# Mixture-of-experts block loop: when region tails are stored, and how the packed expert word reaches the next trip

A Trainium2 kernel in raw Bass, reviewed for correctness before it was run.

## The reference

~~~python
import numpy as np
import jax
import jax.numpy as jnp
def _softmax(x, axis=-1):
    return jax.nn.softmax(x, axis=axis)
def _gelu(x):
    return jax.nn.gelu(x, approximate=True)
def _silu(x):
    return jax.nn.silu(x)
def _sigmoid(x):
    return jax.nn.sigmoid(x)
def _layernorm(x, axis=-1, eps=1e-05):
    m = jnp.mean(x, axis=axis, keepdims=True)
    v = jnp.var(x, axis=axis, keepdims=True)
    return (x - m) / jnp.sqrt(v + eps)
def _scatter_add(tgt, idx, src, axis=0):
    return tgt.at[idx].add(src)
def _segment_sum(src, seg, n):
    return jax.ops.segment_sum(src, seg, n)
kernel_name = 'mk_metaformer_d2_conv_nchw512_r4_e0ccdc'
def setup_inputs(seed: int=0):
    np.random.seed(seed)
    _w = jnp.asarray
    def _rec_inputs():
        import jax
        import jax.numpy as jnp
        _gk = jax.random.key(seed)
        x = -0.0001329 + 0.9999 * jax.random.normal(jax.random.fold_in(_gk, 1), (16, 128, 24, 24), jnp.float32)
        return x
    x = _rec_inputs()
    def _L0_conv_setup():
        import jax, jax.numpy as jnp
        import numpy as np
        from jax import lax
        DW_HASH_CH = 1337
        DW_HASH_KH = 7919
        DW_HASH_KW = 2971
        DW_HASH_LAYER = 104729
        SIGN_HASH_A = 4099
        SIGN_HASH_B = 6151
        SIGN_HASH_C = 14887
        CHANNELS = 128
        KH, KW = (7, 7)
        CODEBOOK_SIZE = 1024
        LAYER_ID = 3
        STRIDE = (1, 1)
        PADDING = ((3, 3), (3, 3))
        def _hash_tables():
            ch = np.arange(CHANNELS).reshape(CHANNELS, 1, 1)
            kh = np.arange(KH).reshape(1, KH, 1)
            kw = np.arange(KW).reshape(1, 1, KW)
            idx = (ch * DW_HASH_CH + kh * DW_HASH_KH + kw * DW_HASH_KW + LAYER_ID * DW_HASH_LAYER) % CODEBOOK_SIZE
            bits = (ch * SIGN_HASH_A + kh * SIGN_HASH_B + kw * SIGN_HASH_C + LAYER_ID * (SIGN_HASH_A + 29)) % 2
            signs = bits.astype(np.float32) * 2.0 - 1.0
            return (jnp.asarray(idx), jnp.asarray(signs))
        _IDX, _SIGNS = _hash_tables()
        key = jax.random.key(seed)
        k1, k2 = jax.random.split(key)
        x = jax.random.normal(k1, (16, CHANNELS, 24, 24), dtype=jnp.float32)
        codebook = jax.random.normal(k2, (CODEBOOK_SIZE,), dtype=jnp.float32) * 0.01
        bias = jnp.zeros((CHANNELS,), dtype=jnp.float32)
        return {'x': x, 'codebook': codebook, 'bias': bias}
    _L0_conv_all = _L0_conv_setup()
    _L0_conv_in = {k: v for k, v in _L0_conv_all.items() if k in ('codebook', 'bias')}
    del _L0_conv_all
    def _L0_ffn_setup():
        import jax, jax.numpy as jnp
        import numpy as np
        D_MODEL = 128
        D_FF = 512
        NUM_EXPERTS = 8
        TOP_K = 2
        key = jax.random.key(seed)
        k_x, k_g, k_w1, k_w2 = jax.random.split(key, 4)
        x = jax.random.normal(k_x, (8, 1024, D_MODEL), dtype=jnp.float32)
        Wg = jax.random.normal(k_g, (D_MODEL, NUM_EXPERTS), dtype=jnp.float32) * (1.0 / np.sqrt(D_MODEL))
        W1 = jax.random.normal(k_w1, (NUM_EXPERTS, D_MODEL, D_FF), dtype=jnp.float32) * (1.0 / np.sqrt(D_MODEL))
        W2 = jax.random.normal(k_w2, (NUM_EXPERTS, D_FF, D_MODEL), dtype=jnp.float32) * (1.0 / np.sqrt(D_FF))
        return {'x': x, 'Wg': Wg, 'W1': W1, 'W2': W2}
    _L0_ffn_all = _L0_ffn_setup()
    _L0_ffn_in = {k: v for k, v in _L0_ffn_all.items() if k in ('Wg', 'W1', 'W2')}
    del _L0_ffn_all
    def _L1_conv_setup():
        import jax, jax.numpy as jnp
        from jax import lax
        import numpy as np
        UP = 2
        DOWN = 2
        PADDING = (11, 10, 11, 10)
        GAIN = float(np.sqrt(2.0))
        SLOPE = 0.2
        CLAMP = 256.0
        UP_TAPS = 12
        IN_CUTOFF = 8.0
        OUT_CUTOFF = 8.0
        IN_HALF_WIDTH = 6.0
        OUT_HALF_WIDTH = 6.0
        TEMP_FS = 32.0
        def _design_lowpass(numtaps, cutoff, width, fs):
            nyq = fs / 2.0
            atten = 2.285 * (numtaps - 1) * np.pi * (width / nyq) + 7.95
            if atten > 50.0:
                beta = 0.1102 * (atten - 8.7)
            elif atten > 21.0:
                beta = 0.5842 * (atten - 21.0) ** 0.4 + 0.07886 * (atten - 21.0)
            else:
                beta = 0.0
            m = np.arange(numtaps) - (numtaps - 1) / 2.0
            c = cutoff / nyq
            h = c * np.sinc(c * m)
            h = h * np.kaiser(numtaps, beta)
            h = h / np.sum(h)
            return h.astype(np.float32)
        def _upfirdn2d_sep(x, f, up, down, pad, gain):
            N, C, H, W = x.shape
            fr = f[::-1].astype(x.dtype)
            kH = fr.reshape(1, 1, -1, 1)
            kW = fr.reshape(1, 1, 1, -1)
            px0, px1, py0, py1 = pad
            xr = x.reshape(N * C, 1, H, W)
            xr = lax.conv_general_dilated(xr, kH, window_strides=(down, 1), padding=((py0, py1 + up - 1), (0, 0)), lhs_dilation=(up, 1))
            xr = lax.conv_general_dilated(xr, kW, window_strides=(1, down), padding=((0, 0), (px0, px1 + up - 1)), lhs_dilation=(1, up))
            Ho, Wo = (xr.shape[2], xr.shape[3])
            return xr.reshape(N, C, Ho, Wo) * gain
        key = jax.random.key(seed)
        k1, k2 = jax.random.split(key)
        x = jax.random.normal(k1, (8, 128, 16, 16), dtype=jnp.float32)
        bias = jax.random.normal(k2, (128,), dtype=jnp.float32) * 0.1
        up_filter = jnp.asarray(_design_lowpass(UP_TAPS, IN_CUTOFF, IN_HALF_WIDTH * 2, TEMP_FS))
        down_filter = jnp.asarray(_design_lowpass(UP_TAPS, OUT_CUTOFF, OUT_HALF_WIDTH * 2, TEMP_FS))
        return {'x': x, 'bias': bias, 'up_filter': up_filter, 'down_filter': down_filter}
    _L1_conv_all = _L1_conv_setup()
    _L1_conv_in = {k: v for k, v in _L1_conv_all.items() if k in ('bias', 'up_filter', 'down_filter')}
    del _L1_conv_all
    def _L1_ffn_setup():
        import jax, jax.numpy as jnp
        import numpy as np
        TOP_K = 2
        key = jax.random.key(seed)
        k0, k1, k2, k3, k4 = jax.random.split(key, 5)
        B, S, D, F, E = (1, 512, 128, 256, 8)
        scale = 0.02
        hidden_states = jax.random.normal(k0, (B, S, D), dtype=jnp.float32)
        router_w = jax.random.normal(k1, (D, E), dtype=jnp.float32) * scale
        w1 = jax.random.normal(k2, (E, D, F), dtype=jnp.float32) * scale
        w2 = jax.random.normal(k3, (E, F, D), dtype=jnp.float32) * scale
        w3 = jax.random.normal(k4, (E, D, F), dtype=jnp.float32) * scale
        return {'hidden_states': hidden_states, 'router_w': router_w, 'w1': w1, 'w2': w2, 'w3': w3}
    _L1_ffn_all = _L1_ffn_setup()
    _L1_ffn_in = {k: v for k, v in _L1_ffn_all.items() if k in ('router_w', 'w1', 'w2', 'w3')}
    del _L1_ffn_all
    return {'x': x, 'L0_conv_codebook': _L0_conv_in['codebook'], 'L0_conv_bias': _L0_conv_in['bias'], 'L0_ffn_Wg': _L0_ffn_in['Wg'], 'L0_ffn_W1': _L0_ffn_in['W1'], 'L0_ffn_W2': _L0_ffn_in['W2'], 'L1_conv_bias': _L1_conv_in['bias'], 'L1_conv_up_filter': _L1_conv_in['up_filter'], 'L1_conv_down_filter': _L1_conv_in['down_filter'], 'L1_ffn_router_w': _L1_ffn_in['router_w'], 'L1_ffn_w1': _L1_ffn_in['w1'], 'L1_ffn_w2': _L1_ffn_in['w2'], 'L1_ffn_w3': _L1_ffn_in['w3']}
def reference(x, L0_conv_codebook, L0_conv_bias, L0_ffn_Wg, L0_ffn_W1, L0_ffn_W2, L1_conv_bias, L1_conv_up_filter, L1_conv_down_filter, L1_ffn_router_w, L1_ffn_w1, L1_ffn_w2, L1_ffn_w3):
    import jax
    import jax.numpy as jnp
    def _L0_conv_ref(x, codebook, bias):
        import jax, jax.numpy as jnp
        import numpy as np
        from jax import lax
        DW_HASH_CH = 1337
        DW_HASH_KH = 7919
        DW_HASH_KW = 2971
        DW_HASH_LAYER = 104729
        SIGN_HASH_A = 4099
        SIGN_HASH_B = 6151
        SIGN_HASH_C = 14887
        CHANNELS = 128
        KH, KW = (7, 7)
        CODEBOOK_SIZE = 1024
        LAYER_ID = 3
        STRIDE = (1, 1)
        PADDING = ((3, 3), (3, 3))
        def _hash_tables():
            ch = np.arange(CHANNELS).reshape(CHANNELS, 1, 1)
            kh = np.arange(KH).reshape(1, KH, 1)
            kw = np.arange(KW).reshape(1, 1, KW)
            idx = (ch * DW_HASH_CH + kh * DW_HASH_KH + kw * DW_HASH_KW + LAYER_ID * DW_HASH_LAYER) % CODEBOOK_SIZE
            bits = (ch * SIGN_HASH_A + kh * SIGN_HASH_B + kw * SIGN_HASH_C + LAYER_ID * (SIGN_HASH_A + 29)) % 2
            signs = bits.astype(np.float32) * 2.0 - 1.0
            return (jnp.asarray(idx), jnp.asarray(signs))
        _IDX, _SIGNS = _hash_tables()
        weight = codebook[_IDX] * _SIGNS.astype(codebook.dtype)
        weight = weight[:, None, :, :]
        out = lax.conv_general_dilated(x, weight, window_strides=STRIDE, padding=PADDING, dimension_numbers=('NCHW', 'OIHW', 'NCHW'), feature_group_count=CHANNELS)
        return out + bias[None, :, None, None]
    def _L0_ffn_ref(x, Wg, W1, W2):
        import jax, jax.numpy as jnp
        import numpy as np
        D_MODEL = 128
        D_FF = 512
        NUM_EXPERTS = 8
        TOP_K = 2
        B, S, D = x.shape
        E = Wg.shape[-1]
        router_logits = jnp.einsum('bsd,de->bse', x, Wg)
        top_logits, top_idx = jax.lax.top_k(router_logits, TOP_K)
        top_w = jax.nn.softmax(top_logits, axis=-1)
        combine = jnp.sum(jax.nn.one_hot(top_idx, E, dtype=x.dtype) * top_w[..., None], axis=-2)
        xt = x.reshape(B * S, D)
        cw = combine.reshape(B * S, E)
        out = jnp.zeros_like(xt)
        for e in range(E):
            h = jax.nn.silu(xt @ W1[e]) @ W2[e]
            out = out + cw[:, e:e + 1] * h
        return out.reshape(B, S, D)
    def _L1_conv_ref(x, bias, up_filter, down_filter):
        import jax, jax.numpy as jnp
        from jax import lax
        import numpy as np
        UP = 2
        DOWN = 2
        PADDING = (11, 10, 11, 10)
        GAIN = float(np.sqrt(2.0))
        SLOPE = 0.2
        CLAMP = 256.0
        UP_TAPS = 12
        IN_CUTOFF = 8.0
        OUT_CUTOFF = 8.0
        IN_HALF_WIDTH = 6.0
        OUT_HALF_WIDTH = 6.0
        TEMP_FS = 32.0
        def _design_lowpass(numtaps, cutoff, width, fs):
            nyq = fs / 2.0
            atten = 2.285 * (numtaps - 1) * np.pi * (width / nyq) + 7.95
            if atten > 50.0:
                beta = 0.1102 * (atten - 8.7)
            elif atten > 21.0:
                beta = 0.5842 * (atten - 21.0) ** 0.4 + 0.07886 * (atten - 21.0)
            else:
                beta = 0.0
            m = np.arange(numtaps) - (numtaps - 1) / 2.0
            c = cutoff / nyq
            h = c * np.sinc(c * m)
            h = h * np.kaiser(numtaps, beta)
            h = h / np.sum(h)
            return h.astype(np.float32)
        def _upfirdn2d_sep(x, f, up, down, pad, gain):
            N, C, H, W = x.shape
            fr = f[::-1].astype(x.dtype)
            kH = fr.reshape(1, 1, -1, 1)
            kW = fr.reshape(1, 1, 1, -1)
            px0, px1, py0, py1 = pad
            xr = x.reshape(N * C, 1, H, W)
            xr = lax.conv_general_dilated(xr, kH, window_strides=(down, 1), padding=((py0, py1 + up - 1), (0, 0)), lhs_dilation=(up, 1))
            xr = lax.conv_general_dilated(xr, kW, window_strides=(1, down), padding=((0, 0), (px0, px1 + up - 1)), lhs_dilation=(1, up))
            Ho, Wo = (xr.shape[2], xr.shape[3])
            return xr.reshape(N, C, Ho, Wo) * gain
        y = _upfirdn2d_sep(x, up_filter, UP, 1, PADDING, float(UP * UP))
        y = y + bias[None, :, None, None]
        y = jnp.where(y >= 0, y, y * SLOPE) * GAIN
        y = jnp.clip(y, -CLAMP, CLAMP)
        y = _upfirdn2d_sep(y, down_filter, 1, DOWN, (0, 0, 0, 0), 1.0)
        return y
    def _L1_ffn_ref(hidden_states, router_w, w1, w2, w3):
        import jax, jax.numpy as jnp
        import numpy as np
        TOP_K = 2
        B, S, D = hidden_states.shape
        E = router_w.shape[1]
        x = hidden_states.reshape(-1, D)
        T = x.shape[0]
        router_logits = x @ router_w
        probs = jax.nn.softmax(router_logits.astype(jnp.float32), axis=-1)
        routing_weights, selected_experts = jax.lax.top_k(probs, TOP_K)
        routing_weights = routing_weights / routing_weights.sum(axis=-1, keepdims=True)
        routing_weights = routing_weights.astype(x.dtype)
        combine = jnp.zeros((T, E), dtype=x.dtype).at[jnp.arange(T)[:, None], selected_experts].add(routing_weights)
        gate = jax.nn.silu(jnp.einsum('td,edf->tef', x, w1))
        up = jnp.einsum('td,edf->tef', x, w3)
        h = gate * up * combine[:, :, None]
        out = jnp.einsum('tef,efd->td', h, w2)
        return out.reshape(B, S, D)
    def _gn(v, G=32, eps=1e-05):
        B_, C_, H_, W_ = v.shape
        g = v.reshape(B_, G, C_ // G, H_, W_)
        m = jnp.mean(g, axis=(2, 3, 4), keepdims=True)
        s = jnp.var(g, axis=(2, 3, 4), keepdims=True)
        return ((g - m) / jnp.sqrt(s + eps)).reshape(v.shape)
    def _ln_c(v, eps=1e-06):
        m = jnp.mean(v, axis=1, keepdims=True)
        s = jnp.var(v, axis=1, keepdims=True)
        return (v - m) / jnp.sqrt(s + eps)
    def _ln_t(v, eps=1e-05):
        m = jnp.mean(v, axis=-1, keepdims=True)
        s = jnp.var(v, axis=-1, keepdims=True)
        return (v - m) / jnp.sqrt(s + eps)
    def _to_tokens(v):
        B_, C_, H_, W_ = v.shape
        return v.reshape(B_, C_, H_ * W_).transpose(0, 2, 1)
    def _from_tokens(t, like):
        B_, C_, H_, W_ = like.shape
        return t.transpose(0, 2, 1).reshape(B_, C_, H_, W_)
    x = x + _L0_conv_ref(_ln_c(x), L0_conv_codebook, L0_conv_bias)
    t = _to_tokens(x)
    t = t + _L0_ffn_ref(_ln_t(t), L0_ffn_Wg, L0_ffn_W1, L0_ffn_W2)
    x = _from_tokens(t, x)
    x = x + _L1_conv_ref(_ln_c(x), L1_conv_bias, L1_conv_up_filter, L1_conv_down_filter)
    t = _to_tokens(x)
    t = t + _L1_ffn_ref(_ln_t(t), L1_ffn_router_w, L1_ffn_w1, L1_ffn_w2, L1_ffn_w3)
    x = _from_tokens(t, x)
    return x
_drawn_inputs = setup_inputs
def setup_inputs(seed=0):
    import zlib
    import numpy as np
    out = dict(_drawn_inputs(seed))
    spreads = {'L0_conv_bias': (0.0, 0.1)}
    factors = {'L1_ffn_router_w': 8.0, 'L1_ffn_w1': 8.0, 'L1_ffn_w2': 8.0, 'L1_ffn_w3': 8.0}
    for name, (base, spread) in spreads.items():
        noise = np.random.default_rng([zlib.crc32(name.encode()), seed]).standard_normal(out[name].shape)
        drawn = base * np.exp(spread * noise) if base else spread * noise
        out[name] = jnp.asarray(drawn.astype(out[name].dtype))
    for name, factor in factors.items():
        out[name] = (out[name] * factor).astype(out[name].dtype)
    return out
~~~

## The kernel before

This version passed the check below.

Parts that the change does not touch are left out, as marked.

~~~python
from contextlib import ExitStack, contextmanager
import numpy as np
import concourse.bass as bass
from concourse import mybir
F32 = mybir.dt.float32
F32R = mybir.dt.float32r
BF16 = mybir.dt.bfloat16
I32 = mybir.dt.int32
U32 = mybir.dt.uint32
ALU = mybir.AluOpType
ACT = mybir.ActivationFunctionType
AX = mybir.AxisListType
P = 128
IMAGES, SIDE = 16, 24
PIXELS = SIDE * SIDE
TOKENS = IMAGES * PIXELS
TILES = TOKENS // P
EXPERTS = 8
FF = 512
BLOCKS = 2 * TILES + EXPERTS
TABLE = BLOCKS + 8
REGION = TOKENS + P
SPARE = TABLE - 2 * TILES
PAY = 132
DEST, WEIGHT = P, P + 1
NORM_STEPS, PICK_STEPS, PLACE_STEPS = 3, 5, 4
CGS, CIN = 5, 26
CP = CGS * SIDE
LAST_CIN = P - CIN * (CGS - 1)
LAST_P = (CGS - 1) * SIDE
TAPS, HALO = 7, 3
WPAD = SIDE + 2 * HALO
NW = SIDE * IMAGES
KLEN = TAPS * CP
WRING, NRING = 4, 3
ROWS = 5
TPX = ROWS * SIDE
QT = 5
IG = 4
IMAGE_GROUPS = IMAGES // IG
GROUPS = IMAGE_GROUPS * QT
NC = IG * P
CHOICES = 2 * IG
ANSWERS = GROUPS * TPX * CHOICES
FIR = 12
UP = 58
PAIRS = UP // 2
PPX = 2 * UP
N_UP = 2 * ROWS + 4
N_DOWN = 2 * ROWS
GAIN = float(np.sqrt(2.0))
@contextmanager
def stage_semaphores(nc, prefix):
    taken = []
    def named(name):
        taken.append(nc.alloc_semaphore(name=prefix + name))
# ... lines 57 to 92 left out
def conv0_phase(nc, io, r, xs, x):
    with ExitStack() as ctx:
        sb = lambda n, s, d=F32: ctx.enter_context(nc.sbuf_tensor(n, s, d))
# ... lines 96 to 105 left out
        ps_stat = [ctx.enter_context(nc.psum_tensor(f"c0_ps{i}", [P, 512], F32)) for i in range(4)]
        ps = [ctx.enter_context(nc.psum_tensor(f"c0_acc{i}", [P, 512], F32)) for i in range(4)]
# ... lines 108 to 115 left out
        Q = NW // 4
# ... lines 117 to 145 left out
        def _(act):
# ... lines 147 to 152 left out
            act.dma_start(r.iota8[:].rearrange("p a e -> p (a e)"), io["iota8"]).then_inc(route_consts, 16)
            act.dma_start(r.blank[:].rearrange("p e c -> p (e c)"), io["blank"]).then_inc(route_consts, 16)
            act.dma_start(xs[EXPERTS * REGION:, :], io["blank_rows"]).then_inc(blank_in, 16)
            def square(q):
                act.wait_ge(centred, q + 1)
# ... lines 158 to 285 left out
class Routing:
    def __init__(self, nc, ctx):
        sb = lambda n, s, d=F32: ctx.enter_context(nc.sbuf_tensor(n, s, d))
# ... lines 289 to 302 left out
class ExpertWeights:
    def __init__(self, nc, ctx, layer):
        sb = lambda n, d=F32: ctx.enter_context(nc.sbuf_tensor(f"{n}_{layer}", [P, EXPERTS * FF], d))
        self.w1h, self.w1l, self.w2 = sb("w1h", F32R), sb("w1l", F32R), sb("w2")
        self.w1f = self.w1l[:].bitcast(F32)
def weights_load(wt, eng, io, layer, w_in):
    k2 = FF // P if layer == 0 else FF // P // 2
    eng.dma_start(wt.w1f, io[f"w1_{layer}"].rearrange("p e f -> p (e f)")).then_inc(w_in, 16)
    eng.dma_start(wt.w2[:].rearrange("p (e k) -> p e k", e=EXPERTS)[:, :, 0:k2 * P],
                  io[f"w2_{layer}"].rearrange("p e c d -> p e (c d)")).then_inc(w_in, 16)
class Norm:
    def __init__(self, nc, ctx, sem, name, eps):
        sb = lambda n, s: ctx.enter_context(nc.sbuf_tensor(f"{name}_{n}", s, F32))
# ... lines 316 to 356 left out
class Router:
    def __init__(self, nc, ctx, sem, r, layer, xs, one_table=True):
        sb = lambda n, s, d=F32: ctx.enter_context(nc.sbuf_tensor(f"r{layer}_{n}", s, d))
        ps = lambda n: ctx.enter_context(nc.psum_tensor(f"r{layer}_ps_{n}", [P, 512], F32))
# ... lines 361 to 453 left out
def route_ranks(ro, pe, ig, q, tb=None):
# ... lines 455 to 459 left out
    out = lambda t: ro.ps_rank[0:px, t * EXPERTS:IG * EXPERTS]
    nc.tensor.matmul(out(0), ro.r.before[0:px, 0:px], ro.picked[0:px].rearrange("p t e -> p (t e)"), start=True, stop=False)
    for t in range(IG - 1):
        nc.tensor.matmul(out(t + 1), ro.r.ones[0:px, 0:px],
                         ro.picked[0:px, t, :].unsqueeze(1).to_broadcast([px, IG - 1 - t, EXPERTS]), start=False, stop=False)
    nc.tensor.matmul(out(0), ro.r.ones[:, 0:px], ro.earlier[:].unsqueeze(1).to_broadcast([P, IG, EXPERTS]),
                     start=False, stop=True).then_inc(ro.rank_ready, 1)
def route_place(ro, dve, ig, q):
    nc, px, g = ro.nc, pixels(q), QT * ig + q
# ... lines 469 to 483 left out
def route_scatter(ro, pool, ig, q):
# ... lines 485 to 487 left out
    for t in range(IG):
        for k in range(2):
            c = 2 * t + k
            ro.nc.gpsimd.indirect_dma_start(ro.xs, bass.IndirectOffsetOnAxis(ap=ro.slot[0:px, q, c:c + 1], axis=0),
                                              ro.xn[0:px, q, k, t, :], None).then_inc(ro.scattered[q], 16)
def route_count_all(ro, pe):
# ... lines 494 to 496 left out
def route_make_table(ro, dve):
# ... lines 498 to 500 left out
    ch.after(nc.vector.tensor_copy(ro.count[:], ro.ps_rank[:, 0:EXPERTS]))
    nc.vector.tensor_tensor(ro.tail_i[:], ro.count[0:1], r.region[0:1, 0:EXPERTS], ALU.add).then_inc(ro.tail_ready, 1)
    ch.after(nc.vector.tensor_scalar(ro.nblk_i[:], ro.count[:], float(P - 1), None, ALU.add))
    ch.after(nc.vector.tensor_scalar(ro.nblk_i[:], ro.nblk_i[:], 7, None, ALU.arith_shift_right))
    ch.after(nc.vector.tensor_copy(ro.nblk[:], ro.nblk_i[:]))
    ch.after(nc.vector.tensor_copy(ro.upto[:, 0:1], ro.nblk[:, 0:1]))
    for e in range(1, EXPERTS):
        ch.after(nc.vector.tensor_tensor(ro.upto[:, e:e + 1], ro.upto[:, e - 1:e], ro.nblk[:, e:e + 1], ALU.add))
    wide = lambda v: v[0:1, :].unsqueeze(1).to_broadcast([1, TABLE, EXPERTS])
    block_no = r.block_no[:].unsqueeze(2).to_broadcast([1, TABLE, EXPERTS])
    ch.after(nc.vector.tensor_tensor(ro.passed[:], block_no, wide(ro.upto), ALU.is_ge))
# ... lines 512 to 516 left out
    ch.after(nc.vector.tensor_scalar(t_j[:], t_j[:], float(P), None, ALU.mult))
    ch.after(nc.vector.scalar_tensor_tensor(t_f[:], t_e[:], float(REGION), t_j[:], ALU.mult, ALU.add))
    nc.vector.tensor_copy(r.table[:, 0, :], t_f[:])
    ch.after(nc.vector.tensor_scalar(t_e[:], t_e[:], float(EXPERTS - 1), None, ALU.min))
    n, shift = TABLE, 1
    while shift < 8:
# ... lines 523 to 525 left out
        shift *= 2
    nc.vector.tensor_copy(r.table[:, 1, 0:n], t_e[:, 0:n])
FIRST_REST = (IMAGE_GROUPS - 2, 1)
class Tables:
    PART = 64
    REST = TABLE - PART
    PACKED = PART - (EXPERTS - 1)
    TABLE_END = TABLE - PACKED
    def __init__(self, nc, ctx, sem, ro, r, room):
        sb = lambda n, s, d=F32: ctx.enter_context(nc.sbuf_tensor(f"tables_{n}", s, d))
        self.nc, self.ro, self.r = nc, ro, r
        n, m = self.PART, self.TABLE_END
        self.part = (sb("wide", [1, n, EXPERTS], BF16), *(sb(k, [1, n])[:] for k in ("expert", "pack", "past", "past_e")))
        cut = lambda at, size: room[:, at:at + size]
        self.rest = (cut(0, m * EXPERTS).rearrange("p (t e) -> p t e", e=EXPERTS),
                     *(cut(m * (EXPERTS + k), m) for k in range(4)))
# ... lines 542 to 560 left out
def tables_passed(tb, dve, ch, scratch, size, at):
# ... lines 562 to 565 left out
    ch.after(tb.nc.vector.tensor_scalar(expert[:, at:at + size], past_e[:, 0:size], float(EXPERTS - 1), None, ALU.min))
def tables_rows(tb, dve, ch, scratch, size, first, n, begin, ready):
    nc, (wide, _, _, past, past_e) = tb.nc, scratch
    ch.after(nc.vector.tensor_tensor(wide[:, 0:size], wide[:, 0:size], n.unsqueeze(1).to_broadcast([1, size, EXPERTS]), ALU.mult))
    ch.after(nc.vector.tensor_reduce(past[:, 0:size], wide[:, 0:size], AX.X, ALU.add))
    ch.after(nc.vector.scalar_tensor_tensor(past[:, 0:size], past[:, 0:size], -1.0, tb.r.block_no[:, 0:size], ALU.mult, ALU.add))
    if begin is not None:
        ch.after(nc.vector.tensor_scalar(past[:, 0:size], past[:, 0:size], begin, None, ALU.add))
    ch.after(nc.vector.scalar_tensor_tensor(past[:, 0:size], past_e[:, 0:size], float(REGION // P), past[:, 0:size],
                                            ALU.mult, ALU.add))
    nc.vector.tensor_scalar(tb.r.table[:, 0, first:first + size], past[:, 0:size], float(P), None, ALU.mult).then_inc(ready, 1)
def tables_pack(tb, dve, ch, scratch, size, first, ready):
    nc, (_, expert, pack, _, _) = tb.nc, scratch
    n, shift, src = size, 1, expert
    while shift < 8:
# ... lines 581 to 583 left out
        shift, src = shift * 2, pack
    nc.vector.tensor_copy(tb.r.table[:, 1, first:first + n], pack[:, 0:n]).then_inc(ready, 1)
def tables_part(tb, dve, step):
    nc, ro, ch = tb.nc, tb.ro, tables_chain(tb, dve)
# ... lines 588 to 605 left out
def tables_rest(tb, dve, step):
    nc, ro, r, ch = tb.nc, tb.ro, tb.r, tables_chain(tb, dve)
    if step == 0:
        need(dve, ro.counted, 1)
        ch.after(nc.vector.tensor_copy(ro.count[0:1], ro.ps_rank[0:1, 0:EXPERTS]))
        nc.vector.tensor_tensor(ro.tail_i[:], ro.count[0:1], r.region[0:1, 0:EXPERTS], ALU.add).then_inc(ro.tail_ready, 1)
        ch.after(nc.vector.tensor_scalar(tb.n_i[:], ro.count[0:1], float(P - 1), None, ALU.add))
        ch.after(nc.vector.tensor_scalar(tb.n_i[:], tb.n_i[:], 7, None, ALU.arith_shift_right))
    elif step == 1:
        ch.after(nc.vector.tensor_copy(tb.upto[:], tb.n_i[:]))
        ch.after(nc.vector.tensor_tensor(tb.n[:], tb.upto[:], tb.done[:, 0:EXPERTS], ALU.subtract))
        ch.after(nc.vector.tensor_tensor(ro.count[0:1], tb.upto[:], tb.done[:, 1:EXPERTS + 1], ALU.subtract))
        tables_sums(tb, dve, ch)
    elif step == 2:
        ch.after(nc.vector.tensor_copy(tb.rest[1][:, 0:EXPERTS - 1], tb.part[1][:, tb.PACKED:tb.PART]))
        tables_passed(tb, dve, ch, tb.rest, tb.REST, EXPERTS - 1)
    elif step == 3:
        tables_rows(tb, dve, ch, tb.rest, tb.REST, tb.PART, ro.count[0:1], tb.done[:, 0:1], tb.rest_ready)
    elif step == 4:
        tables_pack(tb, dve, ch, tb.rest, tb.TABLE_END, tb.PACKED, tb.rest_ready)
    tb.steps = ch.base + ch.n
def route_store_tails(ro, sp):
    sp.wait_ge(ro.tail_ready, 1)
    for e in range(EXPERTS):
        end = sp.value_load(ro.tail_i[0:1, e:e + 1], min_val=0, max_val=EXPERTS * REGION - P)
        sp.dma_start(ro.xs[bass.ds(end, P), :], ro.r.blank[:, e, :]).then_inc(ro.tails, 16)
    sp.wait_ge(ro.tails, 16 * EXPERTS)
def route_finish(ro, pool):
    for q in range(QT):
        pool.wait_ge(ro.scattered[q], 16 * CHOICES * IMAGE_GROUPS)
def route0_phase(nc, io, r, wt, xs, c0_x, x1d):
    with ExitStack() as ctx:
        sem = ctx.enter_context(stage_semaphores(nc, "r0_"))
        ro = Router(nc, ctx, sem, r, 0, xs)
        fa, fb = (ctx.enter_context(nc.sbuf_tensor(n, [P, N_UP * PPX], F32)) for n in ("factor_a", "factor_b"))
        down_b = ctx.enter_context(nc.sbuf_tensor("down_b", [P, N_DOWN * TPX], F32))
        x_in = [sem(f"x_in{q}") for q in range(QT)]
        x_out = [sem(f"x_out{ig}") for ig in range(IMAGE_GROUPS)]
        w_in, w_split, factors_in, g_ready, gh_ready = (sem(n) for n in ("w_in", "w_split", "factors_in", "g", "gh"))
        def store_x(eng, ig):
            eng.dma_start(x1d[ig].rearrange("g h w t c -> (g h) (w t c)"),
                          c0_x[0:CP, ig * SIDE * IG:(ig + 1) * SIDE * IG, :].rearrange("p n c -> p (n c)")).then_inc(x_out[ig], 16)
        block = ctx.enter_context(nc.Block())
        LAST = (IMAGE_GROUPS - 1, QT - 1)
        @block.sync
        def _(sp):
            store_x(sp, 0)
            def load(ig, q):
                if q == 0:
                    sp.wait_ge(x_out[ig], 16)
                if ig:
                    sp.wait_ge(ro.norm.applied, QT * (ig - 1) + q + 1)
                for cg in range(CGS):
                    cw = CIN if cg < CGS - 1 else LAST_CIN
                    sp.dma_start(r.x[0:pixels(q), QT * ig + q, :, cg * CIN:cg * CIN + cw],
                                 x1d[ig, cg, ROWS * q:ROWS * q + pixels(q) // SIDE].rearrange("h w t c -> (h w) t c")[:, :, 0:cw]
                                 ).then_inc(x_in[q], 16)
            def load_weights():
                for dst, name in ((fa, "up_a"), (fb, "up_b"), (r.down, "down_a"), (down_b, "down_b")):
                    sp.dma_start(dst[:], io[name].rearrange("p m k -> p (m k)")).then_inc(factors_in, 16)
                weights_load(wt, sp, io, 0, w_in)
            for q in range(QT):
                load(0, q)
            load_weights()
            for ig in range(1, IMAGE_GROUPS):
                for q in range(QT):
                    load(ig, q)
            route_store_tails(ro, sp)
        @block.scalar
        def _(act):
            act.wait_ge(x_out[0], 16)
            for ig in range(1, IMAGE_GROUPS):
                store_x(act, ig)
            def step(ig, q):
                last = before(ig, q)
                norm_root(ro.norm, act, ig, q)
                if last:
                    route_exponent(ro, act, *last)
                route_copy_rows(ro, act, ig, q)
                route_copy_turned(ro, act, ig, q)
            groups(act, step)
            route_exponent(ro, act, *LAST)
            act.wait_ge(w_in, 32)
            nc.scalar.activation(wt.w1h[:], wt.w1f, ACT.Copy).then_inc(w_split, 1)
            act.wait_ge(g_ready, 1)
            nc.scalar.activation(r.gh[:], fa[:], ACT.Copy).then_inc(gh_ready, 1)
        @block.gpsimd
        def _(pool):
            route_clear(ro, pool)
            groups(pool, lambda ig, q: route_scatter(ro, pool, ig, q))
            route_finish(ro, pool)
        @block.tensor
# ... lines 698 to 708 left out
        def _(dve):
            def step(ig, q):
                last = before(ig, q)
                need(dve, x_in[q], 16 * CGS * (ig + 1), ro.norm.beat)
                norm_measure(ro.norm, dve, ig, q, r.x[0:pixels(q), bass.ds(QT * ig + q, 1)].rearrange("p a t c -> p (a t) c"))
                if last:
                    route_pick(ro, dve, *last)
# ... lines 716 to 730 left out
class Experts:
    U, AHEAD = 8, 7
    STEPS = BLOCKS // U
    def __init__(self, nc, sem, r, wt, layer, xs, ys, sbuf, psum, turn_b=None):
        self.nc, self.r, self.wt, self.layer, self.xs, self.ys, self.turn_b = nc, r, wt, layer, xs, ys, turn_b
        self.chunks = FF // P if layer == 0 else FF // P // 2
        self.hid = self.chunks * P
        self.xg, self.dest, self.weight, self.xh, self.xl, self.gate, self.h, self.ht, self.y = sbuf
# ... lines 739 to 741 left out
        (self.x_turned, self.x_split, self.h_ready, self.gated, self.hid_ready, self.h_turned, self.ht_ready, self.y_done,
         self.y_ready, self.hi_done, self.pool_beat) = (
            sem(n) for n in ("x_turned", "x_split", "h_ready", "gated", "hid_ready", "h_turned", "ht_ready", "y_done",
                             "y_ready", "hi_done", "pool_beat"))
    def written_out(self, step):
        for it in range(self.STEPS):
            for s in range(self.U):
                step(it, s, it == 0)
    def steps(self, eng, step, second_part=None):
        for s in range(self.U):
            step(0, s, True)
        begin = 1
        if second_part is not None:
            with eng.Fori(1, self.turn_b) as it:
                for s in range(self.U):
                    step(it, s, False)
            second_part()
            begin = self.turn_b
        with eng.Fori(begin, self.STEPS) as it:
            for s in range(self.U):
                step(it, s, False)
def experts_load(ex, sp, second_part=None, after_first=None):
    U, AHEAD = ex.U, ex.AHEAD
    row = lambda b: sp.value_load(ex.r.table[0:1, 0, bass.ds(b, 1)], min_val=0, max_val=EXPERTS * REGION + (SPARE - 1) * P)
    def load(b, slot, again):
        start = row(b)
        if again:
            sp.wait_ge(ex.x_split, b - U + 1)
        sp.dma_start(ex.xg[:, slot, :], ex.xs[bass.ds(start, P), :]).then_inc(ex.x_in[slot], 16)
    for s in range(AHEAD):
        load(s, s, False)
    if after_first is not None:
        after_first()
    def step(it, s, first):
        b = U * it + s
        load(b + AHEAD, (s + AHEAD) % U, not first or s + AHEAD >= U)
    ex.steps(sp, step, second_part)
    for s in range(U):
        sp.wait_ge(ex.x_in[s], 16 * (ex.STEPS + (1 if s < AHEAD else 0)))
def experts_scatter(ex, pool):
    U = ex.U
    def step(it, s, first):
        pool.wait_ge(ex.y_ready, U * it + s + 1)
        pool.sem_inc(ex.pool_beat, 1)
        ex.nc.gpsimd.indirect_dma_start(ex.ys, bass.IndirectOffsetOnAxis(ap=ex.dest[:, s:s + 1], axis=0),
                                        ex.y[:, s, :], None).then_inc(ex.stored[s], 16)
    ex.steps(pool, step)
    for s in range(U):
        pool.wait_ge(ex.stored[s], 16 * ex.STEPS)
def experts_multiply(ex, pe, second_part=None, room=None, before_steps=None):
    nc, U, wt, r, chunks = ex.nc, ex.U, ex.wt, ex.r, ex.chunks
    x_turned, x_split, h_ready, hid_ready, h_turned, ht_ready, y_done, y_ready = (
        ex.x_turned, ex.x_split, ex.h_ready, ex.hid_ready, ex.h_turned, ex.ht_ready, ex.y_done, ex.y_ready)
    def experts_from(b):
        return pe.value_load(r.table[0:1, 1, bass.ds(b, 1)], min_val=0, max_val=EXPERTS ** 8 - 1)
    def weights_of(experts, n):
        return ((experts >> (3 * n)) & (EXPERTS - 1)) * FF
    def turn_x(b, s, turn_no, early):
        if early and room is not None:
            room("x", s)
        pe.wait_ge(ex.x_in[s % U], 16 * (turn_no + 1))
# ... lines 803 to 805 left out
    def first_product(b, s, w, early):
        if early and room is not None:
            room("h", s)
        pe.wait_ge(x_split, b + 1)
        if not early:
            pe.wait_ge(hid_ready, b - 1)
        i = s % 2
        nc.tensor.matmul(ex.ps_h[i][:], ex.xl[:, i, :], wt.w1h[:, bass.ds(w, FF)], start=True, stop=False)
        nc.tensor.matmul(ex.ps_h[i][:], ex.xh[:, i, :], wt.w1l[:, bass.ds(w, FF)], start=False, stop=False)
        nc.tensor.matmul(ex.ps_h[i][:], ex.xh[:, i, :], wt.w1h[:, bass.ds(w, FF)], start=False, stop=True
                         ).then_inc(h_ready, 1)
    def turn_h(b, s, early):
        if early and room is not None:
            room("ht", s)
        pe.wait_ge(hid_ready, b + 1)
        if not early:
            pe.wait_ge(ht_ready, b - 1)
        for c in range(chunks):
            ins = nc.tensor.transpose(ex.ps_ht[s % 2][:, c * P:(c + 1) * P], ex.h[:, s % 2, c * P:(c + 1) * P], r.ident[:])
        ins.then_inc(h_turned, 1)
    def second_product(b, s, w, early):
        if early and room is not None:
            room("y", s)
        pe.wait_ge(ht_ready, b + 1)
        if not early:
            pe.wait_ge(y_ready, b - 1)
        for c in range(chunks):
            ins = nc.tensor.matmul(ex.ps_y[s % 2][:, 0:P], ex.ht[:, s % 2, c * P:(c + 1) * P],
                                   wt.w2[:, bass.ds(w + c * P, P)], start=c == 0, stop=c == chunks - 1)
        ins.then_inc(y_done, 1)
    w = {}
    experts = experts_from(0)
    for s in range(2):
        w[s + 1] = weights_of(experts, s)
    for s in range(2):
        turn_x(s, s, 0, True)
    for s in range(2):
        first_product(s, s, w[s + 1], True)
    turn_x(2, 2, 0, False)
    if before_steps is not None:
        before_steps()
    def step(it, s, first):
        b = U * it + s
        turn_h(b, s, first and s < 2)
        turn_x(b + 3, s + 3, it + (1 if s + 3 >= U else 0), False)
        if s == 0:
            begin = 1 if first else 0
            experts = experts_from(0 if first else b - 1)
            for n in range(8):
                w[begin + n] = weights_of(experts, n)
        if not (first and s == 0):
            second_product(b - 1, s - 1, w[s], first and s < 3)
        first_product(b + 2, s + 2, w[s + 3], False)
        if s == 3:
            begin = 9 if first else 8
            experts = experts_from(8 if first else b + 4)
            for n in range(begin, U + 3):
                w[n] = weights_of(experts, n - begin)
    ex.steps(pe, step, second_part)
    second_product(BLOCKS - 1, U - 1, w[U], False)
def experts_activate(ex, act):
    nc, U, layer = ex.nc, ex.U, ex.layer
    def activate(b, s, early):
        act.wait_ge(ex.h_ready, b + 1)
        i = s % 2
        if layer:
            if not early:
                act.wait_ge(ex.hid_ready, b - 1)
            nc.scalar.activation(ex.gate[:, i, :], ex.ps_h[i][:, 0:ex.hid], ACT.Silu).then_inc(ex.gated, 1)
        else:
            if not early:
                act.wait_ge(ex.h_turned, b - 1)
            nc.scalar.activation(ex.h[:, i, :], ex.ps_h[i][:], ACT.Silu).then_inc(ex.hid_ready, 1)
    def answer(b, s):
        act.wait_ge(ex.y_done, b + 1)
        nc.scalar.activation(ex.y[:, s % U, :], ex.ps_y[s % 2][:, 0:P], ACT.Copy,
                             scale=ex.weight[:, s % U:s % U + 1]).then_inc(ex.y_ready, 1)
    activate(0, 0, True)
    activate(1, 1, True)
    def step(it, s, first):
        b = U * it + s
        if not (first and s == 0):
            answer(b - 1, s - 1)
        activate(b + 2, s + 2, False)
    ex.written_out(step)
    answer(BLOCKS - 1, U - 1)
def experts_split(ex, dve, besides=None):
    nc, U, layer, hid = ex.nc, ex.U, ex.layer, ex.hid
    def split(b, s, turn_no, early):
        dve.wait_ge(ex.x_turned, b + 1)
# ... lines 896 to 914 left out
    split(1, 1, 0, True)
    split(2, 2, 0, False)
    if layer:
        gate_product(0, 0, True)
    def step(it, s, first):
        b = U * it + s
        dve.wait_ge(ex.h_turned, b + 1)
        if not (first and s < 2):
            dve.wait_ge(ex.y_done, b - 1)
        nc.vector.tensor_copy(ex.ht[:, s % 2, :], ex.ps_ht[s % 2][:, 0:hid]).then_inc(ex.ht_ready, 1)
        if layer:
            gate_product(b + 1, s + 1, first and s == 0)
        split(b + 3, s + 3, it + (s + 3) // U, False)
        if first and besides is not None:
            besides(s)
    ex.written_out(step)
    if layer:
        gate_product(BLOCKS + 1, U + 1, False)
def expert0_phase(nc, r, wt, xs, ys):
    with ExitStack() as ctx:
        sb = lambda n, s, d=F32: ctx.enter_context(nc.sbuf_tensor(f"e0_{n}", s, d))
        sem = ctx.enter_context(stage_semaphores(nc, "e0_"))
        ps = lambda n: [ctx.enter_context(nc.psum_tensor(f"e0_ps_{n}{i}", [P, 512], F32)) for i in range(2)]
        U = Experts.U
        sbuf = (sb("xg", [P, U, PAY]), sb("dest", [P, U], I32), sb("weight", [P, U]), sb("xh", [P, 2, P], F32R),
                sb("xl", [P, 2, P], F32R), None, sb("h", [P, 2, FF]), sb("ht", [P, 2, FF]), sb("y", [P, U, P]))
        ex = Experts(nc, sem, r, wt, 0, xs, ys, sbuf, (ps("x"), ps("h"), ps("ht"), ps("y")))
        block = ctx.enter_context(nc.Block())
        @block.sync
        def _(sp):
            experts_load(ex, sp)
        @block.gpsimd
        def _(pool):
# ... lines 948 to 957 left out
class Answers:
    def __init__(self, nc, ctx, sem, r, ys, ring):
        self.nc, self.r, self.ring = nc, r, ring
        self.places = ys[0:ANSWERS].rearrange("(g p n) c -> p g (n c)", p=TPX, n=CHOICES)
        self.y = ctx.enter_context(nc.sbuf_tensor(f"answers_{ring}", [P, ring, IG, 2, P], F32))
        self.y_in = [sem(f"y_in{i}") for i in range(ring)]
        self.half, self.added, self.beat = sem("half"), sem("added"), sem("add_beat")
def answers_load(an, sp, ig, q):
    px, s = pixels(q), q % an.ring
    need(sp, an.added, QT * ig + last_user(q, an.ring, QT) + 1)
    sp.dma_start(an.y[0:px, s].rearrange("p t k c -> p (t k c)"),
                 an.places[0:px, bass.ds(QT * ig + q, 1), :].rearrange("p a n -> p (a n)")).then_inc(an.y_in[s], 16)
def answers_add(an, eng, vector, ig, q):
    px, s, g = pixels(q), q % an.ring, QT * ig + q
    per_turn = len(range(s, QT, an.ring))
    x = an.r.x[0:px, bass.ds(g, 1)].rearrange("p a t c -> p (a t) c")
    need(eng, an.y_in[s], 16 * (per_turn * ig + q // an.ring + 1), an.beat)
    vector.tensor_tensor(x, x, an.y[0:px, s, :, 0, :], ALU.add).then_inc(an.half, 1)
    need(eng, an.half, g + 1, an.beat)
    vector.tensor_tensor(x, x, an.y[0:px, s, :, 1, :], ALU.add).then_inc(an.added, 1)
def conv1_expert1_phase(nc, io, r, wt, xs, ys):
    with ExitStack() as ctx:
        sb = lambda n, s, d=F32: ctx.enter_context(nc.sbuf_tensor(f"c1_{n}", s, d))
# ... lines 981 to 983 left out
        R, ARING = 10, 3
        BATCHES = (PAIRS + 1) // 2
        batch_of = lambda b: range(2 * b, min(2 * b + 2, PAIRS))
        xf = sb("xf", [P, 2, NC])
        xh, xl = sb("xh", [P, QT, NC], F32R), sb("xl", [P, QT, NC], F32R)
        a, c = sb("a", [P, ARING, 2, NC]), sb("c", [P, R, NC])
        ro = Router(nc, ctx, sem, r, 1, xs, one_table=False)
        tb = Tables(nc, ctx, sem, ro, r, a[0:1].rearrange("p b t n -> p (b t n)"))
        ps_y = [ctx.enter_context(nc.psum_tensor(f"c1_py{i}", [P, 512], F32)) for i in range(2)]
        ps_z = [ctx.enter_context(nc.psum_tensor(f"c1_pz{i}", [P, 512], F32)) for i in range(3)]
# ... lines 994 to 997 left out
        AHEAD = 7
        LAG = 8
        up_w = lambda m: slice(m * PPX, (m + 1) * PPX)
        last_pair = lambda q: min(ROWS * q + 2 * ROWS - 1, PAIRS - 1)
        MEASURE, ROOT, SCALE, HIGH, SPLIT = ([ROWS * q - n for q in range(QT)] for n in (8, 6, 5, 4, 3))
        DOWN = [last_pair(q) + LAG for q in range(QT)]
        after = lambda n: [s + n for s in DOWN]
        U = Experts.U
        hid = FF // 2
# ... lines 1007 to 1011 left out
        sbuf = (part(U * PAY).rearrange("p (u c) -> p u c", u=U), part(U).bitcast(I32), part(U),
                xh[:, 0, 0:2 * P].rearrange("p (i c) -> p i c", i=2), xl[:, 0, 0:2 * P].rearrange("p (i c) -> p i c", i=2),
                part(2 * hid).rearrange("p (i c) -> p i c", i=2), part(2 * hid).rearrange("p (i c) -> p i c", i=2),
                part(2 * hid).rearrange("p (i c) -> p i c", i=2), part(U * P).rearrange("p (u c) -> p u c", u=U))
        ex = Experts(nc, sem, r, wt, 1, xs, ys, sbuf, ([ps_z[2], ro.ps_t], ps_y, ps_z[0:2], [ro.ps_l, ro.ps_rank]),
                     turn_b=Tables.PART // U - 1)
        ALL = IMAGE_GROUPS
        split_at = lambda it, n: n // 3 if isinstance(it, int) and it == ALL - 1 and n % 3 == 0 and n // 3 < EXPERTS else None
        table_at = lambda it, n: n // 3 if isinstance(it, int) and it == ALL - 1 and n % 3 == 2 and n // 3 <= 5 else None
        block = ctx.enter_context(nc.Block())
        def due(it, n, steps):
            found = [(it - s // PAIRS, q) for q, s in enumerate(steps) if s % PAIRS == n]
            return [(ig, q) for ig, q in found if not isinstance(ig, int) or 0 <= ig < IMAGE_GROUPS]
        def pair(it, n):
            ig, p = it + n // PAIRS, n % PAIRS
            return [(ig, p)] if not isinstance(ig, int) or 0 <= ig < IMAGE_GROUPS else []
        def turns(eng, step):
            def turn(it):
# ... lines 1030 to 1033 left out
            with eng.Fori(1, IMAGE_GROUPS - 1) as it:
                turn(it)
            turn(IMAGE_GROUPS - 1)
            turn(IMAGE_GROUPS)
        @block.sync
        def _(sp):
            sp.wait_ge(xf_clear, 1)
            for i in range(2):
                sp.dma_start(xf[TPX:TPX + 1, i], io["bias1"]).then_inc(bias_in, 16)
            for q in range(2):
                answers_load(an, sp, 0, q)
            weights_load(wt, sp, io, 1, w_in)
            for q in range(2, QT):
                answers_load(an, sp, 0, q)
            with sp.Fori(1, IMAGE_GROUPS) as ig:
                for q in range(QT):
                    answers_load(an, sp, ig, q)
            sp.wait_ge(tb.part_ready, 2)
            for q in range(QT):
                sp.wait_ge(ro.scattered[q], 16 * CHOICES * (FIRST_REST[0] + (1 if q < FIRST_REST[1] else 0)))
            sp.wait_ge(down_done, PAIRS * ALL)
            def second_part():
                sp.wait_ge(tb.rest_ready, 2)
                for q in range(QT):
                    sp.wait_ge(ro.scattered[q], 16 * CHOICES * ALL)
            experts_load(ex, sp, second_part, after_first=lambda: route_store_tails(ro, sp))
        @block.gpsimd
        def _(pool):
            nc.gpsimd.memset(xf[:], 0.0).then_inc(xf_clear, 1)
            def add(ig, q):
                if not isinstance(ig, int) or ig < IMAGE_GROUPS:
                    answers_add(an, pool, nc.gpsimd, ig, q)
            def turn(ig):
                for q in range(QT):
                    add(ig + (q + AHEAD) // QT, (q + AHEAD) % QT)
                    route_scatter(ro, pool, ig, q)
            for n in range(AHEAD):
                add(n // QT, n % QT)
            route_clear(ro, pool)
            turn(0)
            with pool.Fori(1, IMAGE_GROUPS - 2) as ig:
                turn(ig)
            turn(IMAGE_GROUPS - 2)
            turn(IMAGE_GROUPS - 1)
            experts_scatter(ex, pool)
        @block.tensor
        def _(pe):
            def three(out, wcols, k, mv_h, mv_l, start, stop):
                for n, (w, v) in enumerate(((r.gl, mv_h), (r.gh, mv_l), (r.gh, mv_h))):
                    ins = nc.tensor.matmul(out, w[0:k, wcols], v, start=start and n == 0, stop=stop and n == 2)
                return ins
            def up(ig, p):
                t, rho = divmod(p, ROWS)
                if rho == 0 and t < QT:
                    need(pe, xl_ready, QT * ig + t + 1)
                need(pe, y_copied, PAIRS * ig + last_user(p, 2, PAIRS) + 1)
                parts = []
                if t >= 1:
                    parts.append((2 * ROWS + rho, TPX + 1, t - 1) if t == QT else (rho, TPX, t - 1))
                if t < QT:
                    parts.append((ROWS + rho, TPX + 1, t))
# ... lines 1095 to 1122 left out
            def room(what, s):
                if what == "x" and s == 0 or what == "ht":
                    pe.wait_ge(z_added, QT * ALL)
                elif what == "x":
# ... lines 1127 to 1130 left out
                elif s % 2 == 0:
                    pe.wait_ge(ro.picked_ready, QT * ALL)
                else:
                    pe.wait_ge(ro.tail_ready, 1)
            pe.wait_ge(tb.part_ready, 2)
            experts_multiply(ex, pe, lambda: pe.wait_ge(tb.rest_ready, 2), room, lambda: route_count_all(ro, pe))
        @block.scalar
        def _(act):
# ... lines 1139 to 1142 left out
            def normalise(ig, q):
                px = pixels(q)
                need(act, xl_ready, QT * ig + last_user(q, 2, QT) + 1)
                if isinstance(ig, int) and ig == 0 and q < 2:
                    act.wait_ge(bias_split, 1)
                x = r.x[0:px, bass.ds(QT * ig + q, 1)].rearrange("p a t c -> p (a t) c")
                norm_apply_by_act(lnc, act, ig, q, xf[0:px, q % 2].rearrange("p (t c) -> p t c", c=P), x)
            def high_x(ig, q):
# ... lines 1151 to 1158 left out
            def step(it, n):
# ... lines 1160 to 1177 left out
                e = split_at(it, n)
                if e is not None:
                    act.wait_ge(w_in, 32)
                    nc.scalar.activation(wt.w1h[:, e * FF:(e + 1) * FF], wt.w1f[:, e * FF:(e + 1) * FF], ACT.Copy).then_inc(w_high, 1)
# ... lines 1182 to 1185 left out
        def _(dve):
# ... lines 1187 to 1191 left out
            def measure(ig, q):
                g = QT * ig + q
                need(dve, an.added, g + 1, lnc.beat)
                norm_measure(lnc, dve, ig, q, r.x[0:pixels(q), bass.ds(g, 1)].rearrange("p a t c -> p (a t) c"))
            def low_x(ig, q):
                px = pixels(q)
# ... lines 1198 to 1209 left out
            def sum_z(ig, q):
                px, g = pixels(q), QT * ig + q
                need(dve, down_done, PAIRS * ig + last_pair(q) + 1)
                x = r.x[0:px, bass.ds(g, 1)].rearrange("p a t c -> p (a t c)")
                nc.vector.scalar_tensor_tensor(x, ps_z[q % 3][0:px, :], GAIN, x, ALU.mult, ALU.add).then_inc(z_added, 1)
                need(dve, z_added, g + 1, ro.norm.beat)
                norm_measure(ro.norm, dve, ig, q, r.x[0:px, bass.ds(g, 1)].rearrange("p a t c -> p (a t) c"))
            def step(it, n):
                for ig, p in pair(it, n):
# ... lines 1219 to 1338 left out
def metaformer(nc, io, out):
    dram = lambda n, rows, cols: nc.dram_tensor(n, (rows, cols), F32).ap()
    x1 = nc.dram_tensor("x1", (IMAGE_GROUPS, CGS, SIDE, SIDE, IG, CIN), F32).ap()
    xs, ys = dram("routed", EXPERTS * REGION + SPARE * P, PAY), dram("answers", ANSWERS + (EXPERTS + SPARE) * P, P)
    with ExitStack() as ctx:
        r = Routing(nc, ctx)
        with ExitStack() as inner:
            x = inner.enter_context(nc.sbuf_tensor("c0_x", [P, NW, CIN], F32))
# ... lines 1347 to 1354 left out
def kernel(**inputs):
# ... lines 1356 to 1359 left out
    io = {k[3:]: nc.dram_tensor(k, v.shape, mybir.dt.from_np(v.dtype), kind="ExternalInput").ap() for k, v in arrays.items()}
    out = nc.dram_tensor("out", (TOKENS, P), F32, kind="ExternalOutput").ap()
# ... lines 1362 to 1365 left out
~~~

## The change

The change takes scalar work off the start of the expert loops. In the second layer the eight blank tails are no longer stored in one burst before the loader's first trip. They are spread over that trip's unrolled steps, and their completion is awaited only where the second half of the block table begins. On the tensor engine the packed expert word for the next trip is loaded into a register at the end of the current trip, so the next trip starts from a snapshot of it.

~~~diff
--- before.py
+++ after.py
@@ -623,14 +623,13 @@
         tables_rows(tb, dve, ch, tb.rest, tb.REST, tb.PART, ro.count[0:1], tb.done[:, 0:1], tb.rest_ready)
     elif step == 4:
         tables_pack(tb, dve, ch, tb.rest, tb.TABLE_END, tb.PACKED, tb.rest_ready)
     tb.steps = ch.base + ch.n
-def route_store_tails(ro, sp):
-    sp.wait_ge(ro.tail_ready, 1)
-    for e in range(EXPERTS):
-        end = sp.value_load(ro.tail_i[0:1, e:e + 1], min_val=0, max_val=EXPERTS * REGION - P)
-        sp.dma_start(ro.xs[bass.ds(end, P), :], ro.r.blank[:, e, :]).then_inc(ro.tails, 16)
-    sp.wait_ge(ro.tails, 16 * EXPERTS)
+def route_store_tail(ro, sp, e):
+    if e == 0:
+        sp.wait_ge(ro.tail_ready, 1)
+    end = sp.value_load(ro.tail_i[0:1, e:e + 1], min_val=0, max_val=EXPERTS * REGION - P)
+    sp.dma_start(ro.xs[bass.ds(end, P), :], ro.r.blank[:, e, :]).then_inc(ro.tails, 16)
 def route_finish(ro, pool):
     for q in range(QT):
         pool.wait_ge(ro.scattered[q], 16 * CHOICES * IMAGE_GROUPS)
 def route0_phase(nc, io, r, wt, xs, c0_x, x1d):
@@ -669,9 +668,11 @@
             load_weights()
             for ig in range(1, IMAGE_GROUPS):
                 for q in range(QT):
                     load(ig, q)
-            route_store_tails(ro, sp)
+            for e in range(EXPERTS):
+                route_store_tail(ro, sp, e)
+            sp.wait_ge(ro.tails, 16 * EXPERTS)
         @block.scalar
         def _(act):
             act.wait_ge(x_out[0], 16)
             for ig in range(1, IMAGE_GROUPS):
@@ -759,9 +760,9 @@
             begin = self.turn_b
         with eng.Fori(begin, self.STEPS) as it:
             for s in range(self.U):
                 step(it, s, False)
-def experts_load(ex, sp, second_part=None, after_first=None):
+def experts_load(ex, sp, second_part=None, besides=None):
     U, AHEAD = ex.U, ex.AHEAD
     row = lambda b: sp.value_load(ex.r.table[0:1, 0, bass.ds(b, 1)], min_val=0, max_val=EXPERTS * REGION + (SPARE - 1) * P)
     def load(b, slot, again):
         start = row(b)
@@ -769,13 +770,13 @@
             sp.wait_ge(ex.x_split, b - U + 1)
         sp.dma_start(ex.xg[:, slot, :], ex.xs[bass.ds(start, P), :]).then_inc(ex.x_in[slot], 16)
     for s in range(AHEAD):
         load(s, s, False)
-    if after_first is not None:
-        after_first()
     def step(it, s, first):
         b = U * it + s
         load(b + AHEAD, (s + AHEAD) % U, not first or s + AHEAD >= U)
+        if first and besides is not None:
+            besides(s)
     ex.steps(sp, step, second_part)
     for s in range(U):
         sp.wait_ge(ex.x_in[s], 16 * (ex.STEPS + (1 if s < AHEAD else 0)))
 def experts_scatter(ex, pool):
@@ -832,10 +833,14 @@
         for c in range(chunks):
             ins = nc.tensor.matmul(ex.ps_y[s % 2][:, 0:P], ex.ht[:, s % 2, c * P:(c + 1) * P],
                                    wt.w2[:, bass.ds(w + c * P, P)], start=c == 0, stop=c == chunks - 1)
         ins.then_inc(y_done, 1)
+    held = pe.alloc_register(f"e{ex.layer}_experts")
+    def hold_experts(b):
+        pe.reg_load(held, r.table[0:1, 1, bass.ds(b, 1)])
     w = {}
-    experts = experts_from(0)
+    hold_experts(0)
+    experts = pe.snap(held, min_val=0, max_val=EXPERTS ** 8 - 1)
     for s in range(2):
         w[s + 1] = weights_of(experts, s)
     for s in range(2):
         turn_x(s, s, 0, True)
@@ -849,9 +854,9 @@
         turn_h(b, s, first and s < 2)
         turn_x(b + 3, s + 3, it + (1 if s + 3 >= U else 0), False)
         if s == 0:
             begin = 1 if first else 0
-            experts = experts_from(0 if first else b - 1)
+            experts = pe.snap(held, min_val=0, max_val=EXPERTS ** 8 - 1)
             for n in range(8):
                 w[begin + n] = weights_of(experts, n)
         if not (first and s == 0):
             second_product(b - 1, s - 1, w[s], first and s < 3)
@@ -860,10 +865,12 @@
             begin = 9 if first else 8
             experts = experts_from(8 if first else b + 4)
             for n in range(begin, U + 3):
                 w[n] = weights_of(experts, n - begin)
+        if s == U - 1:
+            hold_experts(b)
     ex.steps(pe, step, second_part)
-    second_product(BLOCKS - 1, U - 1, w[U], False)
+    second_product(BLOCKS - 1, U - 1, weights_of(pe.snap(held, min_val=0, max_val=EXPERTS ** 8 - 1), 0), False)
 def experts_activate(ex, act):
     nc, U, layer = ex.nc, ex.U, ex.layer
     def activate(b, s, early):
         act.wait_ge(ex.h_ready, b + 1)
@@ -1051,13 +1058,17 @@
             sp.wait_ge(tb.part_ready, 2)
             for q in range(QT):
                 sp.wait_ge(ro.scattered[q], 16 * CHOICES * (FIRST_REST[0] + (1 if q < FIRST_REST[1] else 0)))
             sp.wait_ge(down_done, PAIRS * ALL)
+            def tails(s):
+                for e in ([], [0], [1], [2], [3], [4], [5], [6, 7])[s]:
+                    route_store_tail(ro, sp, e)
             def second_part():
                 sp.wait_ge(tb.rest_ready, 2)
+                sp.wait_ge(ro.tails, 16 * EXPERTS)
                 for q in range(QT):
                     sp.wait_ge(ro.scattered[q], 16 * CHOICES * ALL)
-            experts_load(ex, sp, second_part, after_first=lambda: route_store_tails(ro, sp))
+            experts_load(ex, sp, second_part, tails)
         @block.gpsimd
         def _(pool):
             nc.gpsimd.memset(xf[:], 0.0).then_inc(xf_clear, 1)
             def add(ig, q):
~~~

## The check

The check is the build for the chip, then a run in the instruction-level simulator with its race detector on. The run must end, and the outputs must be finite and agree with the reference within bounds. The ways it can end:

A. it passes
B. a data race: two accesses to the same memory (SBUF, PSUM or DRAM) that nothing orders, a PSUM bank conflict among them
C. a semaphore race: a wait that different increments can meet, or an increment or clear that is not ordered with a wait and can change what the wait sees
D. deadlock or hang: instructions wait on each other for ever, whether the build finds the cycle, the simulator stops, or the run times out
E. NaN or inf turns up in an output or on the way
F. wrong values: finite, but they differ from the reference by more than the check allows
G. a read of memory that was never written or still holds another tile's data, or an access out of bounds
H. the build refuses the kernel: no space, an operand or instruction that the hardware rules do not allow, or a check of the builder such as low-precision accumulation
I. the chip stops the program with an error

## The review, before the run

**Tail stores against block loads (DRAM `xs`).** This is the riskiest part. Loads 7 to 62 used to follow a wait on all tails, and now the first of them may be in flight together with the tails.
- `turn_b` is 64 // 8 - 1 = 7, so before `second_part` the loader reaches b + AHEAD = 55 + 7 = 62. Only entries of the first table part are used.
- That part is built once group (2, 0) is routed: 2·2304 + 480 = 5088 tokens, or 10176 rows. Full blocks number at least (10176 - 8·127) / 128, rounded up to 72, so 64 full blocks always exist.
- Blocks 0 to 63 therefore lie below each expert's final count. A tail covers [count, count + 128), so the two are disjoint.
- Loads 0 to 6 already ran unordered against the tails in the version that passed.
- Later loads may read tails. `sp.wait_ge(ro.tails, 16 * EXPERTS)` stands in `second_part`, before the loop from trip 7.

**Counts on `ro.tails`.** The lists `([], [0], …, [5], [6, 7])` name each expert once, which gives 8·16 = 128 against a wait for 128. Only the total is awaited, so partial DMA increments cannot satisfy it. Layer 0 keeps its wait after its own loop.

**Deadlock.** SP now waits for `tail_ready` in step 1, after loads 0 to 8.
- Load 8 needs `x_split >= 1`, which the first split supplies.
- `tail_ready` comes from `tables_rest` step 0, which needs `counted`. PE issues `route_count_all` before its steps.
- If that step runs beside DVE's first expert step, as the hook in `experts_split` suggests, DVE needs x turned only up to block 3. The old code blocked SP after 7 loads, so the new one is more permissive.
- PE's `room("y", 1)` wait on `tail_ready` is unchanged.

**Sources of the tails.** `tail_i` is read over more steps. The visible layer-1 code writes it once. `blank` is filled in the first phase. No visible code overwrites either, though the allocation lines are not shown.

**Expert word index.** `hold_experts(b)` at s = 7 reads 8·it + 7. The old read in the next trip was `b - 1` = 8(it+1) - 1, the same entry. Trip 0 uses entry 0 both times.

**Reading earlier than `rest_ready`.** The word for trip 7 is now read in trip 6, at entry 55, before PE's second-part wait.
- The first part packs 64 - 7 = 57 entries, 0 to 56, under `part_ready`. The second part writes from `PACKED` = 57, so entry 55 is ready and not being overwritten.
- The old step 3 of trip 6 already read entry 55 (48 + 3 + 4).
- The last read is entry 151. The packed table ends at 57 + 96 = 153, so it is initialised.

**Register lifetime.** `held` is overwritten only after the last `first_product` and `second_product` of a trip. No weight offset taken from its snapshot is used after that.
- Each trip takes its own `pe.snap(held, …)` inside the loop body, so the value is not a stale expression of a rewritten register.
- The epilogue uses a fresh snapshot with shift 0, which is the expert of block 151. The old `w[U]` was the same.

**Unchanged.** PSUM banks, matmul flags, `x_in` slot counts, `x_split` reuse waits, shapes and numerics are untouched. Layer 0's table is complete before its block starts.

**Least trust.** The hand-allocated register deserves the least. It depends on `snap` copying the register at that point and on PE having one more register to spare. The names are distinct per layer, and the snapshots stand where the rewrite rule requires them.

A 88%, B 3%, C 1%, D 2%, E 0.5%, F 2%, G 0.5%, H 2.5%, I 0.5%.

Forecast: A.

## The result

The version passed the check. It also gave the right result on a Trainium2 chip.

## Why

The version passed the simulator check and also gave the right result on a Trainium2 chip. The reasons below are read from the code. No run with a single part left out is shown.

**Tails beside loads in `xs`.** The loader writes out trip 0, loops over trips 1 to 6 (`turn_b` = 64 // 8 - 1 = 7), and then calls `second_part`. `load(b + AHEAD, …)` reaches at most 48 + 7 + 7 = 62 before that point. Some of these loads may now overlap the tail stores, and no wait on `ro.tails` keeps the two apart.
- What keeps them apart is the address. The first table part has 64 entries. SP starts these loads only after the scatters that `FIRST_REST` = (2, 1) names, which cover 2·2304 + 480 = 5088 tokens, or 10176 rows.
- Eight experts lose at most 8·127 rows to partly filled blocks, so at least 72 full blocks exist. A full block ends at or below its expert's count, and the tail begins at the final count.
- That the first part lists only full blocks is inferred, because the body of `tables_part` is left out.
- The earlier version supports it in part. Its `second_part` already held the wait for the remaining scatters, so loads up to 62 ran ahead of that wait there too, which fits blocks that are already full, and it passed. Its loads 0 to 6 say less: the tails followed a wait for `tail_ready`, which comes after `route_count_all`, and PE issues that after waiting for loads 0 to 2.

**Loads that can meet a tail.** These come from trip 7 on. `sp.wait_ge(ro.tails, 16 * EXPERTS)` now stands in `second_part`, before that loop. The lists `([], [0], [1], [2], [3], [4], [5], [6, 7])` name all eight experts once, so the count ends at 8·16 = 128, the value awaited. Had the wait been dropped with the old function, SP would have had no wait on `ro.tails` in this layer (not run). Had one expert been missing from the lists, SP would have waited on 128 with 112 in the semaphore (not run).

**Waiting on `tail_ready`.** In code order SP issues loads 0 to 8, and then waits in step 1 of trip 0. DVE raises `tail_ready` in `tables_rest` step 0, after `counted`. PE issues `route_count_all` through `before_steps()`, ahead of its own steps. PE itself needs `tail_ready` at `room("y", 1)`, in step 2, where it has turned x only up to block 5. The seven loads ahead of the loop cover that, so SP's later waiting point closes no cycle. Where DVE calls `tables_rest` is in left-out lines.

**Which packed word is held.** `hold_experts(b)` at s = 7 reads entry 8·it + 7. The old read at the next trip's start was entry `b - 1`, which is the same one. After the last trip it is entry 151, and shift 0 gives the expert of block 151, as the old `w[U]` did. Holding `b + 1` would have shifted the offsets taken from the held word by one block, and given wrong values wherever the expert changes (not run).

**The read that moved ahead of `rest_ready`.** At the end of trip 6 PE reads entry 55, before its second-part wait. The first pack writes entries 0 to 56 under `part_ready`, and the rest starts at `PACKED` = 57. The old step 3 of trip 6 already read entry 55 (51 + 4). The margin is one entry, 56. A read of entry 57 or higher at that place would have gone beyond what `part_ready` covers (not run).

**The register.** `held` is rewritten only at the end of step 7, after that step's products. Each trip takes a new `pe.snap(held, …)` in its body, and the epilogue takes its own. An offset built once from the register and carried over the rewrite could have gone stale (not run).

The evidence does not say how many registers PE has to spare. It also does not show whether the change made the kernel faster.

## On a chip

A simulator pass leaves open how the tail stores and block loads interleave on real DMA engines. The Trainium skill's page "DMA: Bandwidth & Descriptors" says that DMAs on one queue are not ordered, and that only a full semaphore count means the data has landed; the code waits for the full 128 on `ro.tails`. The chip run gave the right result, but it shows only the timings that occurred in it.

## The review in hindsight

The forecast was right. Two steps decided it: "Blocks 0 to 63 therefore lie below each expert's final count", which closed the new overlap in `xs`, and "The first part packs 64 - 7 = 57 entries", which closed the read that moved ahead of `rest_ready`. It also compared old and new table indices trip by trip, down to the epilogue's entry 151.

There are two flaws. "That part is built once group (2, 0) is routed" and "64 full blocks always exist" are written as settled. The count holds, but that the first part lists only full blocks rests on `tables_part`, whose body is left out. The review needed to mark it as inferred. Its remark that loads 0 to 6 already ran unordered against the tails is too wide: the old tails followed `tail_ready`, which comes after `route_count_all`, and PE issues that after waiting for loads 0 to 2. At most loads 3 to 6 could overlap the tails there. The register was named least trusted, and its two doubts were honestly left open.

## What to carry to other kernels

When a wait is moved later, list every access that used to follow it and now may not. For each one, find what still orders it or keeps it apart, such as another wait or an address argument with numbers. When a load is hoisted to the end of a loop trip, check the last trip before each phase boundary, because the read now falls ahead of that boundary's wait. When several DMAs in flight together share one semaphore, wait only for the sum of all their increments.
